# A change to a kernel

A Trainium2 kernel in raw Bass. Each change is traced through the code before it is run; then its result is given, and at the end why.

## The inputs

From the reference program:

~~~python
kernel_name = 'mk_recurrent_d1_jaxref_r8_e7a584'
_drawn_inputs = setup_inputs
def setup_inputs(seed: int=0):
    np.random.seed(seed)
    _w = jnp.asarray
    def _L0_attn_setup():
        import jax, jax.numpy as jnp
        import numpy as np
        DIM = 512
        N_HEADS = 32
        HEAD_DIM = DIM // N_HEADS
        key = jax.random.key(seed)
        k0, k1, k2, k3, k4 = jax.random.split(key, 5)
        B, T = (2, 256)
        x = jax.random.normal(k0, (B, T, DIM), dtype=jnp.float32)
        s = 1.0 / np.sqrt(DIM)
        wq = jax.random.normal(k1, (DIM, DIM), dtype=jnp.float32) * s
        wk = jax.random.normal(k2, (DIM, HEAD_DIM), dtype=jnp.float32) * s
        wv = jax.random.normal(k3, (DIM, HEAD_DIM), dtype=jnp.float32) * s
        wo = jax.random.normal(k4, (DIM, DIM), dtype=jnp.float32) * s
        return {'x': x, 'wq': wq, 'wk': wk, 'wv': wv, 'wo': wo}
    _L0_attn_in = _L0_attn_setup()
    def _L0_ffn_setup():
        import jax, jax.numpy as jnp
        import numpy as np
        THRESHOLD = 3.0
        def _ste_quant_rows(a):
            scale = jnp.max(jnp.abs(a), axis=-1, keepdims=True) / 127.0
            scale = jnp.maximum(scale, 1e-08)
            q = jnp.clip(jnp.round(a / scale), -127.0, 127.0) * scale
            return a + jax.lax.stop_gradient(q - a)
        def _linear8bit(x, W, b):
            col_max = jnp.max(jnp.abs(x), axis=tuple(range(x.ndim - 1)))
            outlier = col_max > THRESHOLD
            x_in = jnp.where(outlier, 0.0, x)
            x_out = jnp.where(outlier, x, 0.0)
            y = _ste_quant_rows(x_in) @ _ste_quant_rows(W).T
            y = y + x_out @ W.T + b
            return y
        key = jax.random.key(seed)
        k1, k2, k3, k4, k5 = jax.random.split(key, 5)
        dim1, dim2 = (512, 2048)
        x = jax.random.normal(k1, (4, 256, dim1), dtype=jnp.float32)
        W1 = jax.random.normal(k2, (dim2, dim1), dtype=jnp.float32) * 0.02
        b1 = jax.random.normal(k3, (dim2,), dtype=jnp.float32) * 0.01
        W2 = jax.random.normal(k4, (dim1, dim2), dtype=jnp.float32) * 0.02
        b2 = jax.random.normal(k5, (dim1,), dtype=jnp.float32) * 0.01
        return {'x': x, 'W1': W1, 'b1': b1, 'W2': W2, 'b2': b2}
    _L0_ffn_in = _L0_ffn_setup()
    _d = {'L0_attn_x': _L0_attn_in['x'], 'L0_attn_wq': _L0_attn_in['wq'], 'L0_attn_wk': _L0_attn_in['wk'], 'L0_attn_wv': _L0_attn_in['wv'], 'L0_attn_wo': _L0_attn_in['wo'], 'L0_ffn_W1': _L0_ffn_in['W1'], 'L0_ffn_b1': _L0_ffn_in['b1'], 'L0_ffn_W2': _L0_ffn_in['W2'], 'L0_ffn_b2': _L0_ffn_in['b2']}
    _x0 = _d['L0_attn_x']
    _d['L0_attn_x'] = jax.random.normal(jax.random.fold_in(jax.random.key(seed), 1), (4, 512, 512), dtype=_x0.dtype)
    del _x0
    return _d
def setup_inputs(seed=0):
    import zlib
    import numpy as np
    out = dict(_drawn_inputs(seed))
    spreads = {}
    factors = {'L0_ffn_b1': 64.0, 'L0_ffn_b2': 62.185}
    for name, (base, spread) in spreads.items():
        noise = np.random.default_rng([zlib.crc32(name.encode()), seed]).standard_normal(out[name].shape)
        drawn = base * np.exp(spread * noise) if base else spread * noise
        out[name] = jnp.asarray(drawn.astype(out[name].dtype))
    for name, factor in factors.items():
        out[name] = (out[name] * factor).astype(out[name].dtype)
    return out
~~~

## The kernel

This version passes the check below. Parts that the changes do not touch are left out, as marked.

~~~python
from contextlib import ExitStack
import concourse.bass as bass
from concourse import mybir
ALU = mybir.AluOpType
ACT = mybir.ActivationFunctionType
AX_X = mybir.AxisListType.X
F32 = mybir.dt.float32
F32R = mybir.dt.float32r
BF16 = mybir.dt.bfloat16
P = 128
BANK = 512
LN_EPS = 1e-5
# ... lines 13 to 17 left out
def block_layernorm_attention_ffn(nc, x, wq, wk, wv, wo, W1, b1, W2, b2, out):
    B, T, D = x.shape
    HD = wk.shape[1]
    H = D // HD
    F = W1.shape[0]
    N = B * T
    KT = D // P
    NT = N // P
    QT = T // P
    FT = F // P
# ... lines 28 to 30 left out
    assert T == BANK and D == BANK and HD == 16 and H * HD == D
    x_rows = x.rearrange("b t d -> (b t) d")
    out_rows = out.rearrange("b t d -> (b t) d")
    xn_d = nc.dram_tensor("xn_scratch", (N, D), F32, kind="Internal").ap()
    xe_d = nc.dram_tensor("xe_scratch", (N, D), F32, kind="Internal").ap()
    so_d = nc.dram_tensor("attn_scratch", (N, D), F32, kind="Internal").ap()
    SPILL = 7
    h_d = nc.dram_tensor("h_scratch", (SPILL, P, N), F32, kind="Internal").ap()
# ... lines 39 to 41 left out
    with ExitStack() as whole:
# ... lines 43 to 47 left out
        ps = whole.enter_context(nc.psum_tensor("ps", [P, 8, BANK], F32))
# ... lines 49 to 51 left out
        b1_col = sb("b1_col", [P, FT])
        big_h = sb("big_h", [P, KT, N], F32R)
        big_l = sb("big_l", [P, KT, N], F32R)
        w1_scale = sb("w1_scale", [P, FT])
# ... lines 56 to 71 left out
        def fill_spare(i):
            spare = slice(6 * HD, P)
# ... lines 74 to 86 left out
        xth = [sp_(f"xth{i}", [P, KT, BANK], F32R) for i in range(2)]
        xtl = [sp_(f"xtl{i}", [P, KT, BANK], F32R) for i in range(2)]
# ... lines 89 to 132 left out
        def stack_queries(sp, u):
            b, f = divmod(u, KT)
            tok = slice(T * b, T * (b + 1))
            for hp in range(NPAIR):
                src = slice(2 * HD * hp, 2 * HD * (hp + 1))
                for n, part in enumerate((big_h, big_l, big_h)):
# ... lines 139 to 150 left out
        a_at = {use: n for n, use in enumerate(a_order)}
        high_at = {use: n for n, use in enumerate(u for u in a_order if u[0] in ("t", "kv", "q"))}
# ... lines 153 to 156 left out
        def tiles_of(part):
            if part < 2:
                return slice(QT // 2 * part, QT // 2 * (part + 1))
            return slice(QT * (part - 1), QT * part)
        def rows_of(g):
            return slice(QT * (g % 2), QT * (g % 2 + 1))
        with nc.Block() as block:
# ... lines 164 to 196 left out
            def _(pool):
# ... lines 198 to 207 left out
                scale = float(HD) ** -0.5
                bands = []
                for p in range(2):
                    bands += [(p, HD * p, HD, scale), (p, 2 * HD + HD * p, HD, scale),
                              (2 + p, 4 * HD + HD * p, HD, scale),
# ... lines 213 to 226 left out
                def steps_along(tile, values):
                    step(nc.gpsimd.memset(tile[:, :], 0.0))
                    for t, v in enumerate(values):
# ... lines 230 to 253 left out
            def _(act):
# ... lines 255 to 258 left out
                def normalize(g):
                    act.wait_ge(s_sh, g + 1)
                    for i in range(QT * g, QT * (g + 1) if g else QT // 2):
                        rows = xa[:, i % (2 * QT), :]
                        nc.scalar.activation(rows, rows, ACT.Identity, bias=shift[:, i:i + 1],
                                             scale=rstd[:, i:i + 1]).then_inc(s_xn, 1)
# ... lines 265 to 303 left out
            def _(dve):
# ... lines 305 to 309 left out
                def layernorm(part):
# ... lines 311 to 324 left out
                    step(nc.vector.tensor_tensor(nt_[:, r], rstd[:, r], rstd[:, r], ALU.mult))
                    step(nc.vector.tensor_tensor(nt_[:, r], nt_[:, r], ve[:, r], ALU.mult))
                    step(nc.vector.tensor_scalar(nt_[:, r], nt_[:, r], -0.5, 1.5, ALU.mult, ALU.add))
                    step(nc.vector.tensor_tensor(rstd[:, r], rstd[:, r], nt_[:, r], ALU.mult))
                    if part != 1:
                        nc.vector.scalar_tensor_tensor(out=shift[:, r], in0=mv[:, r, 0], scalar=-1.0, in1=rstd[:, r],
                                                       op0=ALU.mult, op1=ALU.mult).then_inc(s_sh, 1)
                    else:
                        dve.wait_ge(s_xn, QT // 2)
                        for i in range(QT // 2, QT):
                            nc.vector.tensor_scalar(xa[:, i, :], xa[:, i, :], mv[:, i, 0:1], rstd[:, i:i + 1],
                                                    ALU.subtract, ALU.mult).then_inc(s_xn, 1)
# ... lines 337 to 349 left out
                for kind, g, k in a_order:
                    n = a_at[(kind, g, k)]
                    if kind == "t":
# ... lines 353 to 360 left out
                        if k == KT - 1:
                            if g + 1 < B:
                                layernorm(g + 2)
                            for j in range(KT):
                                nc.vector.tensor_reduce(colmax[:, j, g:g + 1], ps[:, a_at[("t", g, j)] % 8, :], AX_X,
                                                        ALU.max, apply_absolute_value=True).then_inc(s_paf, 1)
                    if kind == "kv":
# ... lines 368 to 373 left out
                        for p in range(2):
                            step(nc.vector.tensor_scalar(km[:, g, p, :], kvh, cols[:, p:p + 1], None,
                                                         ALU.mult))
                            ins = nc.vector.scalar_tensor_tensor(out=km[:, g, p, :], in0=kvl,
                                                                 scalar=cols[:, 2 + p:3 + p],
                                                                 in1=km[:, g, p, :].bitcast(F32),
                                                                 op0=ALU.mult, op1=ALU.add)
# ... lines 381 to 388 left out
                    if kind == "b1":
                        dve.wait_ge(s_pa, n + 1)
                        nc.vector.tensor_copy(b1_col[:, :], ps[:, n % 8, 0:FT]).then_inc(s_paf, 1)
                        dve.wait_ge(s_const, ALL_READY)
                        step(nc.vector.tensor_reduce(colm[:, :], colmax[:, :, :], AX_X, ALU.max))
                        step(nc.vector.tensor_scalar(magc[:, :], colm[:, :], THRESHOLD, MAGIC, ALU.is_le,
                                                     ALU.mult))
                        for c in range(KT):
                            last = nc.vector.tensor_scalar(diag[:, c, :], ident_b[:, :], magc[:, c:c + 1], None,
                                                           ALU.mult)
# ... lines 399 to 406 left out
            def _(pe):
# ... lines 408 to 423 left out
                for kind, g, k in a_order:
# ... lines 425 to 451 left out
                    if kind == "q":
                        c = slice(P * k, P * (k + 1))
# ... lines 454 to 552 left out
        def spread_over(windows):
            return {T0 + CH * w + at: (j, k) for j, (w, steps) in enumerate(windows) for k, at in enumerate(steps)}
# ... lines 555 to 567 left out
        def projected(g, after=0):
# ... lines 569 to 582 left out
        def tail_tile(g, after=0):
# ... lines 584 to 592 left out
        misc_at = {use: n for n, use in enumerate(misc)}
# ... lines 594 to 599 left out
        def group_of(kt):
            return next(n for n, kts in enumerate(GROUPS) if kt in kts)
        with nc.Block() as block:
# ... lines 603 to 609 left out
            def quantize_x(dve, i, part):
                if part == 0:
# ... lines 612 to 614 left out
                    nc.vector.tensor_reduce(xs[:, 0:1], xm[:, :], AX_X, ALU.max,
                                            apply_absolute_value=True).then_inc(s_xst, 1)
                if part == 1:
                    dve.wait_ge(s_xst, 3 * i + 1)
                    nc.vector.tensor_scalar(xs[:, 1:2], xs[:, 0:1], 1.0 / QMAX, SCALE_MIN, ALU.mult,
# ... lines 620 to 623 left out
                if part == 3:
                    dve.wait_ge(s_xst, 3 * i + 3)
                    nc.vector.scalar_tensor_tensor(out=xm[:, :], in0=xi[:, :], scalar=xs[:, 0:1],
                                                   in1=magic_row[:, :], op0=ALU.mult,
# ... lines 628 to 681 left out
            def _(pool):
# ... lines 683 to 685 left out
                for g in range(STEPS):
                    u = unit_at(g, XMASK_AT)
                    if u >= 0:
# ... lines 689 to 691 left out
                        nc.gpsimd.tensor_tensor(xm[:, :], xi[:, :], inlier_row[:, :],
                                                ALU.mult).then_inc(s_xm, 1)
# ... lines 694 to 703 left out
                    if u >= 0:
                        pool.wait_ge(s_d2, 3 * u + 2)
                        for p, t in ((0, ta), (1, tb)):
                            r = rec[:, p, :].rearrange("p (a o) -> p a o", o=1).broadcast_to([P, T // 32, HD])
                            nc.gpsimd.tensor_tensor(ta[:, :, HD * p:HD * (p + 1)], t[:, :, 0:HD], r,
                                                    ALU.mult).then_inc(s_nm, 1)
# ... lines 710 to 768 left out
            def _(dve):
# ... lines 770 to 796 left out
                for g in range(STEPS):
                    if g < CH * U:
# ... lines 799 to 812 left out
                        nc.vector.tensor_reduce(dst, src, AX_X, ALU.max).then_inc(s_red, 1)
# ... lines 814 to 830 left out
                    if unit_at(g, W1_SCALE_AT) == U - 1:
                        dve.wait_ge(s_w1n[0], 16)
                        nc.vector.tensor_reduce(w1_rec[:, 0:1], xi[:, :], AX_X, ALU.max,
                                                apply_absolute_value=True).then_inc(s_w1st, 1)
                        dve.wait_ge(s_w1st, 1)
                        nc.vector.tensor_scalar(w1_scale[:, 0:1], w1_rec[:, 0:1], 1.0 / QMAX, SCALE_MIN, ALU.mult,
                                                ALU.max).then_inc(s_w1st, 1)
                        dve.wait_ge(s_w1st, 2)
                        nc.vector.reciprocal(w1_rec[:, 1:2], w1_scale[:, 0:1]).then_inc(s_w1st, 1)
                        dve.wait_ge(s_w1st, 3)
                        nc.vector.scalar_tensor_tensor(out=w1t_0[:, :], in0=xi[:, :], scalar=w1_rec[:, 1:2],
                                                       in1=magic_row[:, :], op0=ALU.mult,
                                                       op1=ALU.add).then_inc(s_w1m, 1)
                    if unit_at(g, W2_SCALE_AT) == U - 1:
                        dve.wait_ge(s_w2p, 16)
                        nc.vector.tensor_reduce(cst[:, 2:3], probs[0][:, 0:F], AX_X, ALU.max,
                                                apply_absolute_value=True).then_inc(s_w2st, 1)
                        dve.wait_ge(s_w2st, 1)
                        nc.vector.tensor_scalar(w2_scale[:, 0:1], cst[:, 2:3], 1.0 / QMAX, SCALE_MIN, ALU.mult,
# ... lines 850 to 867 left out
            def _(pe):
                def max_piece(u, c):
# ... lines 870 to 878 left out
                    for qt, own, p0, npar in PIECES[m]:
                        rows = slice(0, P if own else 6 * HD)
                        keys = slice(P * qt, P * qt + P) if own else slice(0, P * qt)
# ... lines 882 to 924 left out
                def project(b, j, k):
# ... lines 926 to 931 left out
                    c = slice(P * j, P * (j + 1))
# ... lines 933 to 963 left out
                            pe.wait_ge(s_red, CH * U)
                        else:
                            pe.wait_ge(s_xlo, i - NMAX + 1)
                        for k in range(KT):
                            last = nc.tensor.transpose(ps[:, MAXB[i % NMAX], P * k:P * (k + 1)],
                                                       tail_rows[:, i % 2, P * k:P * (k + 1)], ident[:, :])
                        last.then_inc(s_tt, 1)
                    if unit_at(g, W1_TURN_AT) == U - 1:
                        pe.wait_ge(s_w1r, 1)
                        pe.wait_ge(s_exp, 2 * NB * U)
                        for k in range(KT):
                            last = nc.tensor.transpose(ps[:, STB[0], P * k:P * (k + 1)], w1t_0[:, P * k:P * (k + 1)],
                                                       ident[:, :])
                        last.then_inc(s_w1t, 1)
        attn_ctx.close()
        ffn = ExitStack()
        sf = sb_in(ffn)
        ON = FT - SPILL
        h_on = sf("h_on", [P, ON, N])
        absmax = sf("absmax", [P, N])
        magic2 = sf("magic2", [P, FT])
        am2 = sf("am2", [P, NT])
        h_scale = sf("h_scale", [P, NT])
        h_rec = sf("h_rec", [P, NT])
        w1n_0 = sf("w1n0", [P, D])
        w2n = sf("w2n", [P, F])
        habs = sf("habs", [P, N])
        one = ExitStack()
        s1 = sb_in(one)
        NC = N // BANK
        w1n = [w1n_0, s1("w1n1", [P, D])]
        w1t = [w1t_0, s1("w1t_second", [P, D])]
        w1h = [w1h_0, s1("w1_high_second", [P, KT, P], F32R)]
        w1l = [w1l_0, s1("w1_low_second", [P, KT, P], F32R)]
        w2e = [s1(f"w2e{i}", [P, D]) for i in range(2)]
        w1x = s1("w1_blocks", [P, D])
        hs = [s1(f"hs{i}", [P, N]) for i in range(2)]
# ... lines 1001 to 1007 stand in the diff
        s_w2ev = sem("w2_turned")
        s_w1k, s_w1x = s_x0[0:2], s_x0[2]
        s_w1u = sem("w1_turned")
        s_w2st_d = [sem(f"w2_stored{i}") for i in range(2)]
        s_hb = sem("h_full")
        s_he = sem("h_evicted")
        s_hst = [sem(f"h_stored{i}") for i in range(2)]
        s_cm = sem("feature_max_step")
        s_c2 = sem("feature_magic_ready")
        s_ab = sem("h_abs_ready")
        s_acc = sem("absmax_step")
        s_t2 = sem("absmax_transposed")
        HB, SQ = 4, 32
        def w2_pieces(f):
            return {0: (f,), 1: (f, f + 1), 2: (f + 1,), 3: ()}[f % KT]
        def late_x(f, c):
            return range(EARLY + 2 * c - 2, EARLY + 2 * c) if f == 0 and c in (1, 2) else ()
        aux = []
        for f in range(FT):
            for c in range(NC):
                aux += [("x", i) for i in late_x(f, c)]
                if c == 2 and f == 0:
                    aux.append(("w1", 1))
        aux_at = {use: n for n, use in enumerate(aux)}
        one.close()
        two = ExitStack()
        s2 = sb_in(two)
        HALF = N // 2
        rec_row, w2_row = w2n, w1n_0
        b2_row = s2("b2_row", [P, D])
        hq = [habs[:, HALF * i:HALF * (i + 1)] for i in range(2)]
        hl_ = [s2(f"hload{i}", [P, HALF]) for i in range(2)]
        w2f = [ob[:, i, :] for i in range(2)]
        yb2 = s2("yb2", [P, 4, D])
        LB = 3
        sob = [s2(f"sob{i}", [P, D]) for i in range(LB)]
        xb = [s2(f"xb{i}", [P, D]) for i in range(LB)]
# ... lines 1045 to 1056 left out
        load_at = {m: n for n, m in enumerate(loads)}
        s_b2 = sem("b2_loaded")
        s_sc = sem("token_scale_step")
        s_bc = sem("broadcast_full")
        s_rr = sem("broadcast_evicted")
        s_rm2 = sem("first_rows_scaled")
# ... lines 1063 to 1088 left out
        REC_BANK = (0, 1, 6, 7)
        def partners(i):
            if i < HT:
                return sob[i % LB][:, :], xb[i % LB][:, :]
            return h_on[:, i - HT, 0:D], h_on[:, i - HT, D:2 * D]
# ... lines 1094 to 1101 left out
        with nc.Block() as block:
            def abs_h(act, f):
# ... lines 1104 to 1106 left out
                nc.scalar.activation(habs[:, :], h_tile(f), ACT.Abs, scale=inl2[:, f:f + 1]).then_inc(s_ab, 1)
            def h_tile(f):
                return hs[f % 2][:, :] if f < SPILL else h_on[:, f - SPILL, :]
            @block.sync
            def _(sp):
# ... lines 1112 to 1149 left out
                for f in range(FT):
# ... lines 1151 to 1162 left out
                    if f < SPILL:
                        sp.wait_ge(s_he, NC * (f + 1))
                        sp.dma_start(h_d[f, :, :], hs[f % 2][:, :]).then_inc(s_hst[f % 2], 16)
                for i in range(2):
                    sp.wait_ge(s_w1k[i], X_LOADED + 16 * (FT - 2) // 2)
                    sp.wait_ge(s_hst[i], 16 * ((SPILL + 1 - i) // 2))
                def keep_w2(m):
                    sp.wait_ge(s_v4, m + 1)
                    for n, part in enumerate((w2h, w2l)):
                        sp.dma_start(w2p_d[m, n, :, :], part[m % RB].bitcast(F32)).then_inc(s_wk[m % 2], 16)
                def bring_w2(m):
                    round_multiplied(sp, m - RB)
                    sp.wait_ge(s_wk[m % 2], 32 * FT // 2)
                    for n, part in enumerate((w2h, w2l)):
                        sp.dma_start(part[m % RB].bitcast(F32), w2p_d[m - FT, n, :, :]).then_inc(s_wb[m % RB], 16)
                def load_h(n):
                    m = loads[n]
                    hf, kk = divmod(m, FT)
                    if n >= 2:
                        sp.wait_ge(s_q1, loads[n - 2])
                    sp.dma_start(hl_[n % 2][:, :], h_d[ORDER[kk], :, HALF * hf:HALF * (hf + 1)]
                                 ).then_inc(s_hl[n % 2], 16)
                def load_last(i):
                    if LB <= i < HT:
                        sp.wait_ge(s_z, i - LB + 1)
                    if i == HT:
                        sp.wait_ge(s_q1, FT + ON - 1)
                    loaded = s_sol[i % LB] if i < HT else s_late[i - HT]
                    so_to, x_to = partners(i)
                    sp.dma_start(so_to, so_d[P * i:P * (i + 1), :]).then_inc(loaded, 16)
                    sp.dma_start(x_to, x_rows[P * i:P * (i + 1), :]).then_inc(loaded, 16)
                def store(i):
                    if i == NT - 1:
                        sp.wait_ge(s_zl, 1)
                    else:
                        sp.wait_ge(s_z, i + 1)
                    sp.dma_start(out_rows[P * i:P * (i + 1), :], yb[i % HT]).then_inc(s_out[i % (HT // 2)], 16)
# ... lines 1200 to 1206 stand in the diff
                sp.dma_start(b2_row[:, :], b2.rearrange("(o n) -> o n", o=1).broadcast_to([P, D])).then_inc(s_b2, 16)
                for i in range(2):
                    sp.wait_ge(s_obs[i], 16 * (NT // 2 - 1))
                for i in range(LB):
                    load_last(i)
                for m in range(M2):
                    if m + 1 in load_at and load_at[m + 1] + 2 < len(loads):
                        load_h(load_at[m + 1] + 2)
                    if 2 <= m < FT - 2:
                        load_w2(m + 2)
                    if m < FT:
                        keep_w2(m)
                    if FT - 2 <= m < M2 - 2:
                        bring_w2(m + 2)
                    i = m - FT - 4
                    if 0 <= i < HT:
                        store(i)
                        if i + LB < HT:
                            load_last(i + LB)
                    if FT + ON <= m:
                        for i in range(HT + (m - FT - ON) * HT // SPILL, HT + (m - FT - ON + 1) * HT // SPILL):
                            load_last(i)
                for i in range(HT, NT):
                    store(i)
                for i in range(HT // 2):
                    sp.wait_ge(s_out[i], 32 * NT // HT)
            @block.gpsimd
            def _(pool):
                nc.gpsimd.memset(absmax[:, :], 0.0).then_inc(s_acc, 1)
                def round_w1(f):
                    pool.wait_ge(s_w1m, f + 1)
                    if f == 1:
                        nc.gpsimd.tensor_tensor(w1t[f % 2][:, :], w1t[f % 2][:, :], magic_row[:, :],
                                                ALU.subtract).then_inc(s_w1r, 1)
                    else:
                        nc.gpsimd.tensor_tensor(w1n[f % 2][:, :].rearrange("p (b k i) -> p k b i", b=HB, k=KT),
                                                w1t[f % 2][:, :].rearrange("p (k b i) -> p k b i", b=HB, k=KT),
# ... lines 1244 to 1258 left out
                def bias(i):
# ... lines 1260 to 1265 left out
                for i in range(HT):
                    bias(i)
                    if i:
                        residual(i - 1)
                for i in range(HT - 1, NT - 1):
                    residual(i)
            @block.scalar
            def _(act):
                def silu(i):
                    act.wait_ge(s_y2, i + 1)
                    nc.scalar.activation(scaled(i), scaled(i), ACT.Silu).then_inc(s_g, 1)
                def high_w2(m):
                    act.wait_ge(s_v2, m + 1)
                    if m >= RB:
                        round_multiplied(act, m - RB)
                        act.wait_ge(s_wk[m % 2], 32 * (m // 2))
                    nc.scalar.copy(w2h[m % RB], w2f[m % 2]).then_inc(s_v3, 1)
                def high_w1(f):
                    if f == 1:
                        n = aux_at[("w1", f)]
                        act.wait_ge(s_aux, n + 1)
                        dst = w1h[f % 2][:, :, :].rearrange("p k f -> p (k f)")
                        rows = ps[:, 4 + n % 4, :]
                    else:
                        act.wait_ge(s_w1x, X_LOADED + 16 * HB * (f - 1))
                        act.wait_ge(s_hb, NC * (f - 1))
                        dst = w1h[f % 2][:, :, :].rearrange("p k (a j) -> p k a j", a=HB)
                        rows = w1t[f % 2][:, :].rearrange("p (a k j) -> p k a j", a=HB, k=KT)
                    nc.scalar.copy(dst, rows).then_inc(s_w1hi, 1)
                def high_x(i):
                    n = aux_at[("x", i)]
                    act.wait_ge(s_aux, n + 1)
                    nc.scalar.copy(big_h[:, :, P * i:P * (i + 1)],
                                   ps[:, 4 + n % 4, :].rearrange("p (k t) -> p k t", k=KT)).then_inc(s_xh, 1)
                for f in range(FT):
                    for c in range(NC):
                        for i in late_x(f, c):
                            high_x(i)
                        act.wait_ge(s_hb, NC * f + c + 1)
                        if c == 0 and f == 1:
                            act.wait_ge(s_obt, 16 * len(TAIL_OUT))
                        if c == 0 and 2 <= f < SPILL:
# ... lines 1308 to 1315 stand in the diff
                            abs_h(act, f - 1)
                        if c == 2 and f == 0:
# ... lines 1318 to 1324 stand in the diff
                            nc.scalar.activation(last_abs[:, t], h_tile(f)[:, t], ACT.Abs).then_inc(s_ab, 1)
                act.wait_ge(s_bc, 1)
                nc.scalar.copy(w2_row[:, :], ps[:, 0, :]).then_inc(s_rr, 1)
                def copy_rec(g):
                    act.wait_ge(s_bc, g + 2)
                    nc.scalar.copy(rec_row[:, BANK * g:BANK * (g + 1)], ps[:, REC_BANK[g], :]).then_inc(s_rr, 1)
                def high_rows(c):
                    r = slice(BANK * c, BANK * (c + 1))
# ... lines 1333 to 1340 stand in the diff
                for m in range(M2):
                    if 1 < m < FT:
                        high_w2(m)
                    if m >= FT:
                        round_multiplied(act, m - RB)
                    if m:
                        act.wait_ge(s_q2, m)
                        nc.scalar.copy(hqh[m % RB], hq[m % 2]).then_inc(s_q3, 1)
                    if 0 <= m - FT - 2 < HT:
                        silu(m - FT - 2)
                for i in range(HT, NT):
                    silu(i)
            @block.vector
            def _(dve):
                def scale_w1(f):
                    dve.wait_ge(s_w1n[f % 2], 16 * (f // 2 + 1))
                    nc.vector.tensor_reduce(cst[:, 0:1], w1n[f % 2][:, :], AX_X, ALU.max,
                                            apply_absolute_value=True).then_inc(s_w1st, 1)
                    dve.wait_ge(s_w1st, 3 * f + 1)
                    nc.vector.tensor_scalar(w1_scale[:, f:f + 1], cst[:, 0:1], 1.0 / QMAX, SCALE_MIN, ALU.mult,
                                            ALU.max).then_inc(s_w1st, 1)
                    dve.wait_ge(s_w1st, 3 * f + 2)
                    nc.vector.reciprocal(cst[:, 1:2], w1_scale[:, f:f + 1]).then_inc(s_w1st, 1)
                    dve.wait_ge(s_w1st, 3 * f + 3)
                    if f == 2:
                        dve.wait_ge(s_w1t, 1)
                    if f > 2:
                        dve.wait_ge(s_w1lo, f - 1)
                    nc.vector.scalar_tensor_tensor(out=w1t[f % 2][:, :], in0=w1n[f % 2][:, :], scalar=cst[:, 1:2],
                                                   in1=magic_row[:, :], op0=ALU.mult, op1=ALU.add).then_inc(s_w1m, 1)
                def turn_w1(f):
                    dve.wait_ge(s_w1r, f + 1)
                    if f > 2:
                        dve.wait_ge(s_w1k[(f - 1) % 2], X_LOADED + 16 * ((f - 1) // 2))
                    nc.vector.transpose(w1x[:, :], w1n[f % 2][:, :]).then_inc(s_w1u, 1)
                def turn_w2(q):
                    j, part = divmod(q, KT)
# ... lines 1378 to 1394 left out
                def scale_w2(j):
                    dve.wait_ge(s_w2n, 16 * (j + 1))
                    if j:
                        nc.vector.tensor_reduce(cst[:, 2:3], w2n[:, :], AX_X, ALU.max,
                                                apply_absolute_value=True).then_inc(s_w2st, 1)
                        dve.wait_ge(s_w2st, 3 * j + 1)
                        nc.vector.tensor_scalar(w2_scale[:, j:j + 1], cst[:, 2:3], 1.0 / QMAX, SCALE_MIN, ALU.mult,
# ... lines 1402 to 1405 left out
                    nc.vector.tensor_scalar(w2n[:, :], w2n[:, :], cst[:, 3:4], None, ALU.mult).then_inc(s_w2s, 1)
                def feature_max(f):
                    dve.wait_ge(s_he, NC * (f + 1))
                    nc.vector.tensor_reduce(inl2[:, f:f + 1], h_tile(f), AX_X, ALU.max,
                                            apply_absolute_value=True).then_inc(s_cm, 1)
                    dve.wait_ge(s_cm, f + 1)
                    nc.vector.tensor_scalar(magic2[:, f:f + 1], inl2[:, f:f + 1], THRESHOLD, MAGIC, ALU.is_le,
                                            ALU.mult).then_inc(s_c2, 1)
# ... lines 1414 to 1419 left out
                def token_scales(g):
                    r = slice(QT * g, QT * (g + 1))
                    dve.wait_ge(s_t2, g + 1)
                    nc.vector.tensor_reduce(am2[:, r], ps[:, 4 + g, :].rearrange("p (j f) -> p j f", j=QT), AX_X,
                                            ALU.max).then_inc(s_sc, 1)
                    dve.wait_ge(s_sc, 3 * g + 1)
                    nc.vector.tensor_scalar(h_scale[:, r], am2[:, r], 1.0 / QMAX, SCALE_MIN, ALU.mult,
                                            ALU.max).then_inc(s_sc, 1)
                    dve.wait_ge(s_sc, 3 * g + 2)
                    nc.vector.reciprocal(h_rec[:, r], h_scale[:, r]).then_inc(s_sc, 1)
                def quantize_w2(m):
                    f = ORDER[m % FT]
                    dve.wait_ge(s_w2f[m % 2], 16 * (m // 2 + 1))
                    if m >= 2:
                        dve.wait_ge(s_v4, m - 1)
                    nc.vector.tensor_scalar(w2f[m % 2], w2f[m % 2], magic2[:, f:f + 1],
                                            magic2[:, f:f + 1], ALU.add, ALU.subtract).then_inc(s_v2, 1)
                def scale_h(m):
                    hf, kk = divmod(m, FT)
                    f = ORDER[kk]
                    t = slice(HALF * hf, HALF * (hf + 1))
                    if m in load_at:
                        n = load_at[m]
                        dve.wait_ge(s_hl[n % 2], 16 * (n // 2 + 1))
                        src = hl_[n % 2][:, :]
                    else:
                        src = h_on[:, f - SPILL, t]
                    if m == FT:
                        dve.wait_ge(s_rr, NC + 1)
                    if m == 2:
                        dve.wait_ge(s_r3, NC // 2)
                    if m > 2:
                        dve.wait_ge(s_q4, m - 2)
                    nc.vector.tensor_tensor(hq[m % 2], src, rec_row[:, t], ALU.mult).then_inc(s_q1, 1)
                def round_h(m):
                    f = ORDER[m % FT]
                    dve.wait_ge(s_q1, m)
                    nc.vector.tensor_scalar(hq[m % 2], hq[m % 2], magic2[:, f:f + 1],
                                            magic2[:, f:f + 1], ALU.add, ALU.subtract).then_inc(s_q2, 1)
                def low_w2(m):
                    dve.wait_ge(s_v3, m + 1)
                    nc.vector.tensor_tensor(w2l[m % RB], w2f[m % 2], w2h[m % RB].bitcast(F32),
                                            ALU.subtract).then_inc(s_v4, 1)
                def low_h(m):
                    dve.wait_ge(s_q3, m)
# ... lines 1465 to 1473 stand in the diff
                    nc.vector.tensor_scalar(hq[0][:, r], hq[0][:, r], magic2[:, SPILL:SPILL + 1],
                                            magic2[:, SPILL:SPILL + 1], ALU.add, ALU.subtract).then_inc(s_r1, 1)
                def low_rows(c):
                    dve.wait_ge(s_r2, c + 1)
                    r = slice(BANK * c, BANK * (c + 1))
                    nc.vector.tensor_tensor(hql[0][:, r], hq[0][:, r], hqh[0][:, r].bitcast(F32),
                                            ALU.subtract).then_inc(s_r3, 1)
                def take(i):
                    if i == 0:
                        dve.wait_ge(s_rr, NC + 1)
                    dve.wait_ge(s_sum, i + 1)
                    nc.vector.scalar_tensor_tensor(out=scaled(i), in0=ps[:, i % HT, :],
                                                   scalar=h_scale[:, i:i + 1], in1=w2_row[:, :],
                                                   op0=ALU.mult, op1=ALU.mult).then_inc(s_y1, 1)
                def add_bias(i):
                    dve.wait_ge(s_y1, i + 1)
                    nc.vector.tensor_tensor(scaled(i), scaled(i), b2_row[:, :], ALU.add).then_inc(s_y2, 1)
                def gate(i):
                    dve.wait_ge(s_g, i + 1)
                    if i < HT:
                        dve.wait_ge(s_sol[i % LB], 32 * (i // LB + 1))
                    else:
                        dve.wait_ge(s_late[i - HT], 32)
                        dve.wait_ge(s_out[i % (HT // 2)], 32)
                    nc.vector.tensor_tensor(yb[i % HT], scaled(i), partners(i)[0],
                                            ALU.mult).then_inc(s_gz, 1)
                scale_w1(1)
                for f in range(FT):
                    if f == 0:
                        for i in range(EARLY, NT):
                            low_x(i)
                        scale_w1(2)
                        low_w1(1)
                    if f and f + 2 < FT:
                        scale_w1(f + 2)
                    if f:
                        feature_max(f - 1)
                    if f + 2 < FT:
                        turn_w1(f + 2)
                    if f % KT == 0:
                        scale_w2(f // KT)
                    for q in w2_pieces(f):
                        turn_w2(q)
                    if f:
                        accumulate_max(f - 1)
                f = FT - 1
                def take_last(c):
                    t = slice(BANK * c, BANK * (c + 1))
                    dve.wait_ge(s_ab, f + c + 1)
                    nc.vector.scalar_tensor_tensor(out=absmax[:, t], in0=last_abs[:, t], scalar=inl2[:, f:f + 1],
# ... lines 1524 to 1539 stand in the diff
                                        ALU.is_le).then_inc(s_c2, 1)
                dve.wait_ge(s_c2, 2 * (f + 1))
# ... lines 1542 to 1550 stand in the diff
                low_rows(0)
                round_rows(1)
                take_last(3)
                token_scales(2)
                low_rows(1)
                token_scales(3)
                for m in range(M2):
                    if m + 1 < M2:
                        scale_h(m + 1)
                        if m == 1:
                            low_h(1)
                        round_h(m + 1)
                        if 0 < m < FT - 1:
                            quantize_w2(m + 1)
                    if 1 < m < FT:
                        low_w2(m)
                    if m > 1:
                        low_h(m)
                    if m == FT:
                        for i in range(HT):
                            take(i)
                    if 0 <= m - FT - 3 < HT:
                        gate(m - FT - 3)
                dve.wait_ge(s_b2, 16)
                take(HT)
                add_bias(HT)
                for i in range(HT + 1, NT):
                    take(i)
                    gate(i - 1)
                    add_bias(i)
                gate(NT - 1)
                dve.wait_ge(s_gz, NT)
                nc.vector.tensor_tensor(yb[HT - 1], yb[HT - 1], partners(NT - 1)[1], ALU.add).then_inc(s_zl, 1)
            @block.tensor
            def _(pe):
                def aux_bank(use):
                    n = aux_at[use]
                    if n >= 4:
                        kind, i = aux[n - 4]
                        pe.wait_ge({"x": s_xlo, "w1": s_w1lo}[kind], i + 1)
                    return ps[:, 4 + n % 4, :]
                def transpose_x(i):
                    dst = aux_bank(("x", i))
                    pe.wait_ge(s_xel[i - EARLY], 16)
                    for k in range(KT):
                        last = nc.tensor.transpose(dst[:, P * k:P * (k + 1)], xe[i - EARLY][:, P * k:P * (k + 1)],
                                                   ident[:, :])
                    last.then_inc(s_aux, 1)
                def transpose_w1(f):
                    dst = aux_bank(("w1", f))
                    pe.wait_ge(s_w1r, f + 1)
                    for k in range(KT):
                        last = nc.tensor.transpose(dst[:, P * k:P * (k + 1)], w1t[f % 2][:, P * k:P * (k + 1)],
                                                   ident[:, :])
                    last.then_inc(s_aux, 1)
                def spread(src, bank):
                    for j in range(QT):
                        last = nc.tensor.matmul(ps[:, bank, P * j:P * (j + 1)], src[:, j:j + 1].broadcast_to([P, P]),
                                                ident[:, :], start=True, stop=True)
                    last.then_inc(s_bc, 1)
                for f in range(FT):
                    pe.wait_ge(s_w1lo, f + 1)
                    for c in range(NC):
                        for i in late_x(f, c):
                            transpose_x(i)
                        if c == 2 and f == 0:
                            transpose_w1(1)
                        if f == 0:
                            pe.wait_ge(s_xlo, QT * (c + 1))
                        if f:
                            pe.wait_ge(s_he, NC * (f - 1) + c + 1)
                        t = slice(BANK * c, BANK * (c + 1))
                        dst = ps[:, c, :]
                        for k in range(KT):
                            nc.tensor.matmul(dst, w1h[f % 2][:, k, :], big_h[:, k, t], start=(k == 0), stop=False)
                            nc.tensor.matmul(dst, w1h[f % 2][:, k, :], big_l[:, k, t], start=False, stop=False)
# ... lines 1627 to 1633 stand in the diff
                def transpose_max(c):
                    pe.wait_ge(s_acc, FT + c + 1)
                    for j in range(QT):
                        t = BANK * c + P * j
                        last = nc.tensor.transpose(ps[:, 4 + c, P * j:P * (j + 1)], absmax[:, t:t + P], ident[:, :])
                    last.then_inc(s_t2, 1)
                transpose_max(0)
                transpose_max(1)
                def multiply(m, i):
                    kk = m % FT
                    t = slice(P * i, P * (i + 1))
                    nc.tensor.matmul(ps[:, i, :], hqh[m % RB][:, t], w2h[m % RB], start=(kk == 0), stop=False)
                    nc.tensor.matmul(ps[:, i, :], hqh[m % RB][:, t], w2l[m % RB], start=False, stop=False)
                    return nc.tensor.matmul(ps[:, i, :], hql[m % RB][:, t], w2h[m % RB], start=False,
                                            stop=(kk == FT - 1))
                def ready(m):
                    if m < FT:
                        pe.wait_ge(s_v4, m + 1)
                    else:
                        pe.wait_ge(s_wb[m % RB], 32 * (m // RB - FT // RB + 1))
                    pe.wait_ge(s_q4, m)
                def spread_scales(g):
                    pe.wait_ge(s_sc, 3 * g + 3)
                    spread(h_rec[:, QT * g:QT * (g + 1)], REC_BANK[g])
                pe.wait_ge(s_rr, 1)
                spread_scales(0)
                spread_scales(1)
                transpose_max(2)
                pe.wait_ge(s_v4, 1)
                for i in range(HT):
                    if i % QT == 0:
                        pe.wait_ge(s_r3, i // QT + 1)
                    if i == QT - 1:
                        transpose_max(3)
                    if i == QT:
                        spread_scales(2)
                        spread_scales(3)
                    if i in REC_BANK:
                        pe.wait_ge(s_rr, REC_BANK.index(i) + 2)
# ... lines 1673 to 1701 left out
def kernel(**inputs):
# ... lines 1703 to 1712 left out
    for i, (shape, dtype) in enumerate(_OUTS):
# ... lines 1714 to 1719 left out
~~~

## The check

Each version is built for the chip and then run in the instruction-level simulator with its race detector on. The run must end, and the outputs must be finite and agree with the reference within bounds. A version can fail by a data race, a semaphore race, a deadlock, NaN or inf, wrong values, a read of memory that it has not written, or a refusal by the build. The simulator fills memory that was never written with NaN and refuses most reads of bytes that still belong to an earlier tile. The race detector takes semaphore waits and drains, with what follows from them, as order. Queue order serves between TensorE's matmuls and transposes, except in the row-tile case below; on another engine it does not order a compute instruction's write after an earlier compute instruction's read, whatever the distance. It also counts as data races, when nothing orders them, two engines on one PSUM bank and 32-partition quadrant, reads included; two matmuls from different row tiles of one tiling mode into one bank and quadrant; and two Pool instructions in which different Q7 cores both read or both write the same 16 partitions, the cores being counted from each operand's start partition. A wait on an engine's compute instruction covers its earlier compute instructions. Most reads of SBUF or PSUM bytes last written under another tensor's name are refused, padding included.

## Change 1, to the kernel above

~~~diff
--- before.py
+++ after.py
@@ -1001,7 +1001,9 @@
         xe = [inlier_row[:, :]] + [hs[1][:, D * i:D * (i + 1)] for i in range(3)]
         last_abs = hs[0]
         inl2 = s1("inl2", [P, FT])
-        cmax = s1("cmax", [P, NC])
+        cmax = s1("cmax", [P, NC + 1])
+        LAST_PARTS = [slice(BANK * c, BANK * (c + 1)) for c in range(NC - 1)]
+        LAST_PARTS += [slice(N - BANK, N - BANK // 2), slice(N - BANK // 2, N)]
         s_w2n = sem("w2_loaded")
         s_w2s = sem("w2_scaled")
         s_aux = sem("aux_full")
@@ -1200,7 +1202,7 @@
                 load_w2(2)
                 load_w2(3)
                 sp.wait_ge(s_hb, NC * FT)
-                sp.wait_ge(s_he, NC * FT)
+                sp.wait_ge(s_he, NC * FT + 1)
                 sp.wait_ge(s_acc, FT + NC)
                 load_h(0)
                 load_h(1)
@@ -1308,8 +1310,11 @@
                             act.wait_ge(s_hst[f % 2], 16 * (f // 2))
                             act.wait_ge(s_cm, f - 1)
                             act.wait_ge(s_ab, f - 1)
-                        nc.scalar.activation(h_tile(f)[:, BANK * c:BANK * (c + 1)], ps[:, c, :], ACT.Identity,
-                                             bias=b1_col[:, f:f + 1], scale=w1_scale[:, f:f + 1]).then_inc(s_he, 1)
+                        for t in (LAST_PARTS[NC - 1:] if f == FT - 1 and c == NC - 1
+                                  else [slice(BANK * c, BANK * (c + 1))]):
+                            nc.scalar.activation(h_tile(f)[:, t], ps[:, c, t.start - BANK * c:t.stop - BANK * c],
+                                                 ACT.Identity, bias=b1_col[:, f:f + 1],
+                                                 scale=w1_scale[:, f:f + 1]).then_inc(s_he, 1)
                         if c == 1 and 2 <= f + 1 < FT:
                             high_w1(f + 1)
                         if c == (0 if f == FT - 1 else 1) and f:
@@ -1318,7 +1323,7 @@
                             high_w1(1)
                         if f == FT - 1:
                             t = slice(BANK * c, BANK * (c + 1))
-                            act.wait_ge(s_he, NC * f + c + 1)
+                            act.wait_ge(s_he, NC * f + c + 1 + (c == NC - 1))
                             if c == NC // 2:
                                 high_w2(0)
                                 high_w2(1)
@@ -1333,8 +1338,8 @@
                     act.wait_ge(s_r1, c + 1)
                     nc.scalar.copy(hqh[0][:, r], hq[0][:, r]).then_inc(s_r2, 1)
                 copy_rec(0)
+                high_rows(0)
                 copy_rec(1)
-                high_rows(0)
                 high_rows(1)
                 copy_rec(2)
                 copy_rec(3)
@@ -1465,9 +1470,10 @@
                     nc.vector.tensor_tensor(hql[m % RB], hq[m % 2], hqh[m % RB].bitcast(F32),
                                             ALU.subtract).then_inc(s_q4, 1)
                 def scale_rows(c):
-                    dve.wait_ge(s_rr, c + 2)
+                    dve.wait_ge(s_bc, c + 2)
                     r = slice(BANK * c, BANK * (c + 1))
-                    nc.vector.tensor_tensor(hq[0][:, r], h_on[:, 0, r], rec_row[:, r], ALU.mult).then_inc(s_rm2, 1)
+                    nc.vector.tensor_tensor(hq[0][:, r], h_on[:, 0, r], ps[:, REC_BANK[c], :],
+                                            ALU.mult).then_inc(s_rm2, 1)
                 def round_rows(c):
                     dve.wait_ge(s_rm2, c + 1)
                     r = slice(BANK * c, BANK * (c + 1))
@@ -1524,16 +1530,16 @@
                                                    in1=absmax[:, t], op0=ALU.mult, op1=ALU.max).then_inc(s_acc, 1)
                 quantize_w2(0)
                 quantize_w2(1)
-                for c in range(NC):
+                for c, t in enumerate(LAST_PARTS):
                     if c == NC - 1:
                         low_w2(0)
                         low_w2(1)
                     dve.wait_ge(s_he, NC * f + c + 1)
-                    nc.vector.tensor_reduce(cmax[:, c:c + 1], h_tile(f)[:, BANK * c:BANK * (c + 1)], AX_X,
+                    nc.vector.tensor_reduce(cmax[:, c:c + 1], h_tile(f)[:, t], AX_X,
                                             ALU.max, apply_absolute_value=True).then_inc(s_cm, 1)
-                dve.wait_ge(s_cm, f + NC)
+                dve.wait_ge(s_cm, f + NC + 1)
                 nc.vector.tensor_reduce(inl2[:, f:f + 1], cmax[:, :], AX_X, ALU.max).then_inc(s_cm, 1)
-                dve.wait_ge(s_cm, f + NC + 1)
+                dve.wait_ge(s_cm, f + NC + 2)
                 nc.vector.tensor_scalar(magic2[:, f:f + 1], inl2[:, f:f + 1], THRESHOLD, MAGIC, ALU.is_le,
                                         ALU.mult).then_inc(s_c2, 1)
                 nc.vector.tensor_scalar(inl2[:, f:f + 1], inl2[:, f:f + 1], THRESHOLD, None,
@@ -1542,9 +1548,9 @@
                 dve.wait_ge(s_acc, f + 1)
                 take_last(0)
                 take_last(1)
-                take_last(2)
                 token_scales(0)
                 token_scales(1)
+                take_last(2)
                 scale_rows(0)
                 round_rows(0)
                 scale_rows(1)
@@ -1627,7 +1633,7 @@
                             last = nc.tensor.matmul(dst, w1l[f % 2][:, k, :], big_h[:, k, t], start=False,
                                                     stop=(k == KT - 1))
                         last.then_inc(s_hb, 1)
-                pe.wait_ge(s_he, NC * FT)
+                pe.wait_ge(s_he, NC * FT + 1)
                 spread(w2_scale, 0)
                 for kind, i in aux[-4:]:
                     pe.wait_ge({"x": s_xlo, "w1": s_w1lo}[kind], i + 1)
~~~

### Trace

1. The hunks, in order.
- H1: `cmax` grows to [P, 5]; `LAST_PARTS` has five token slices.
- H2: SP's wait on `s_he` goes from 64 to 65.
- H3: ACT splits the eviction of (f=15, c=3) from bank 3 in two, which adds one `s_he` increment.
- H4: ACT's wait before the last `Abs` gets +1 at c=3.
- H5: ACT's order becomes `copy_rec(0)`, `high_rows(0)`, `copy_rec(1)`.
- H6: `scale_rows` waits on `s_bc` instead of `s_rr` and reads `ps[:, REC_BANK[c], :]` instead of `rec_row`.
- H7: DVE reduces five parts into `cmax`; the `s_cm` waits get +1.
- H8: `take_last(2)` moves after `token_scales(0)` and `token_scales(1)`.
- H9: PE's wait on `s_he` goes from 64 to 65.

2. Constants. B=4, T=512, N=2048, NT=16, QT=4, FT=16, NC=4, HALF=1024, `REC_BANK = (0, 1, 6, 7)`. `LAST_PARTS` is 0:512, 512:1024, 1024:1536, 1536:1792, 1792:2048.

3. `s_he` on ACT (H3, H4). Eviction (f, c) gives 4f+c+1: (0,0) gives 1, (7,2) gives 31, (15,2) gives 63. At (15,3), `LAST_PARTS[3:]` has two slices. The PSUM columns are 1536-1536 to 1792-1536 = 0:256, then 256:512, giving 64 and 65. Both are inside bank 3 and the shapes match the outputs. The wait before `Abs` is `NC * f + c + 1 + (c == NC - 1)`: 61, 62, 63, then 65. The `Abs` of 1536:2048 therefore follows both halves.

4. Other `s_he` waiters (H2, H9). SP and PE now wait for 65, the final value, so it is reachable and covers all evictions. PE's loop wait `NC * (f - 1) + c + 1` peaks at 60. `feature_max(f - 1)` peaks at 60, and SP's spill wait peaks at 28. All lie below the added increment and mean what they meant before.

5. `cmax` and `s_cm` (H1, H7). `feature_max(0..14)` leaves `s_cm` at 15. With f=15, DVE waits for `s_he` 61, 62, 63, 64, 65 at c=0..4. Part 3 (1536:1792) needs 64 and part 4 needs 65, so both match. The reduces write `cmax` columns 0..4, which takes `s_cm` to 20. The wait `f + NC + 1` = 20 covers all five writes before `cmax[:, :]` is read, so no column is unwritten. That reduce gives 21 = `f + NC + 2`. `low_w2(0)` and `low_w2(1)` still run once, at c=3. The growth is 4 bytes per partition.

6. `take_last(2)` moved (H8). Do the `s_acc` counts keep their meaning? The memset and 15 `accumulate_max` calls give 16, consistent with `dve.wait_ge(s_acc, f + 1)`. `take_last(0..3)` are still in index order, giving 17..20. `transpose_max(c)` waits for `FT + c + 1` = 17+c. `token_scales(0)` and `token_scales(1)` wait for `s_t2` 1 and 2, which need only 17 and 18. No cycle arises here.

7. Operand legality (H6). `tensor_tensor(hq[0][:, r], h_on[:, 0, r], ps[:, REC_BANK[c], :])` has one SBUF input and one fp32 PSUM input, both [128, 512]. The Trainium skill, page "PSUM — Partial Sum Buffer", lets VectorE take one tensor input from PSUM, so the build accepts this.

8. Is the new read ordered after its writer? `s_bc` is incremented by `spread`: `spread(w2_scale, 0)` gives 1, `spread_scales(0)` gives 2 (bank 0), `spread_scales(1)` gives 3 (bank 1), then 4 and 5. `scale_rows(0)` waits for 2 and `scale_rows(1)` for 3. Each read follows the four matmuls that fill its bank under the name `ps`. This read-after-write is closed by `dve.wait_ge(s_bc, c + 2)`.

9. Who else is on bank 0 at `s_bc` = 2? `copy_rec(0)` does `act.wait_ge(s_bc, g + 2)`, then `nc.scalar.copy(rec_row[...], ps[:, REC_BANK[g], :])`. That is ACT reading bank 0 on all 128 partitions, released by the same value as DVE's read. Before the change, `dve.wait_ge(s_rr, c + 2)` placed `scale_rows` after the copy, and it read SBUF.
- Is DVE's read ordered after ACT's copy? DVE's preceding waits are `s_ab` ≤ 18, `s_t2` ≤ 2, `s_sc` ≤ 5, `s_acc`, `s_c2` and `s_bc` 2. The `s_ab` increments come from `Abs` instructions earlier on ACT than the copy. PE waited only for `s_rr` 1, the `w2_row` copy, before `spread_scales(0)`. Nothing reaches `s_rr` 2.
- Is ACT's copy ordered after DVE's read? `copy_rec(0)` waits only on `s_bc` 2. That derives from `s_sc` 3, from `token_scales(0)`, which is earlier on DVE than `scale_rows(0)`.
- Neither direction is ordered. The check counts two engines on one bank and quadrant as a race, reads included. The same skill page reports that a ScalarE read against a VectorE read on one bank and quadrant collides and returns wrong data. This is a data race on bank 0.

10. Bank 1 and the reorder (H5). ACT now runs `copy_rec(0)`, then `high_rows(0)` (waits `s_r1` 1, from `round_rows(0)`), then `copy_rec(1)` (waits `s_bc` 3). So `copy_rec(1)` follows `round_rows(0)` but not `scale_rows(1)`, which is next on DVE and waits only for `s_bc` 3. `low_rows(0)`, which waits on `s_r2`, comes after `scale_rows(1)`. ACT and DVE read bank 1 unordered, a second race of the same kind.

11. Later overwrite of banks 0 and 1 by `multiply(0, i)`. PE waits `s_r3` 1 at i=0. `low_rows(0)` follows `scale_rows(0)` and `scale_rows(1)` on DVE, and a wait covers the engine's earlier instructions. ACT's copies are covered by `s_rr` 2 and 3 through `REC_BANK.index(i) + 2`. Both write-after-read pairs are ordered.

12. Deadlock before the race? PE: `s_he` 65, spread, `transpose_max(0)`, `transpose_max(1)`, `s_rr` 1, `spread_scales(0)` (needs `s_sc` 3), `spread_scales(1)` (needs 6). DVE supplies these in `token_scales(0)` and `token_scales(1)`. `take_last(2)` needs `s_ab` 18, which ACT gives before it waits on `s_bc`. `high_rows(0)` needs `round_rows(0)`, which needs only `s_bc` 2. PE's wait for `s_rr` 3 at i=1 needs `copy_rec(1)`, which needs only `s_r1` 1 and `s_bc` 3. Every wait is met, and the run reaches step 9's accesses.

13. The dropped `s_rr` wait also bears on `scale_h(1)`, which reads `rec_row[:, 0:1024]`. Its chain on DVE includes `low_rows(1)`, waiting `s_r2` 2 from `high_rows(1)`, which follows `copy_rec(0)` and `copy_rec(1)` on ACT. That read stays ordered.

14. Weighing. The split eviction and the `s_he`, `s_cm` and `s_acc` counts are consistent, the new operand is legal, and no cycle appears. The pair `copy_rec(0)` on ACT and `scale_rows(0)` on DVE has no ordering on any schedule, since both hang on `s_bc` ≥ 2 alone; it is met first. The pair on bank 1 follows. The forecast is a data race, reported as a PSUM bank conflict between ScalarE and VectorE on bank 0.

Verdict before the run: it fails with a data race (chance of passing: 4 in 100).

### Result

The version failed with a data race.

~~~text
PsumBankConflict: PSUM bank conflict (core 0): Activation READ(ps) and the earlier DVE READ(ps) both use PSUM bank 0, partitions 0-31, and nothing orders them: the earlier instruction is DVE instruction #942 and engine Activation is only synchronized with DVE instructions through #937.
Prior Instruction I-8627 : DVE TensorTensor wait:S[broadcast_full]>=2 out=[dt.float32@habs_set:[[2048, 128], [1, 512]]] in=[dt.float32@h_on_set:[[18432, 128], [1, 512]], dt.float32@ps_set:[[4096, 128], [1, 512]]] op=AluOpType.mult  update:S[first_rows_scaled]++1
Current Instruction I-8030 : ACT TensorCopy wait:S[broadcast_full]>=2 out=[dt.float32@w2n_set:[[2048, 128], [1, 512]]] in=[dt.float32@ps_set:[[4096, 128], [1, 512]]]  update:S[broadcast_evicted]++1
~~~

## Trying a fix

Step 9 found this: I-8030 is `copy_rec(0)`, I-8627 `scale_rows(0)`, both released by `broadcast_full` 2; Activation knows DVE through #937, not #942. Step 10's bank 1 pair needs the same cure. Making `copy_rec` wait for `s_rm2` keeps the direct PSUM read.

~~~diff
--- before.py
+++ after.py
@@ -1333,4 +1333,6 @@
                 def copy_rec(g):
                     act.wait_ge(s_bc, g + 2)
+                    if g < NC // 2:
+                        act.wait_ge(s_rm2, g + 1)
                     nc.scalar.copy(rec_row[:, BANK * g:BANK * (g + 1)], ps[:, REC_BANK[g], :]).then_inc(s_rr, 1)
                 def high_rows(c):
~~~

`scale_rows(c)` raises `s_rm2` to c+1, so both copies follow DVE's reads of banks 0 and 1. No cycle appears: `scale_rows(0)` and `scale_rows(1)` need only `s_bc` 2 and 3 and precede `low_rows(0)`, DVE's first wait on `s_r2`. `copy_rec(2)` and `copy_rec(3)` have no paired DVE read. The remaining risk is a second fault hidden behind the first, perhaps in an alias set up in left-out lines; the printed counts suggest none. Chance of passing: 88 in 100.

The patched version passed the check.

The run confirms that both copies can wait for the reads of `scale_rows` without deadlock; the patched version was not run on a chip. The patch cures the fault. It gives up that `copy_rec(0)` and `copy_rec(1)` may start before DVE has read their banks. The bank 1 wait was not tested alone.

## Why change 1 failed

The deciding rule is that two engines on one bank and 32-partition quadrant count as a data race when nothing orders them, reads included; the check states it, and the Trainium skill, page "PSUM — Partial Sum Buffer", says that two engines may not use one bank and quadrant at once, reads included. Before the change, `scale_rows` read `rec_row` in SBUF after `dve.wait_ge(s_rr, c + 2)`. A run on a chip would go wrong if the reads overlap in time: that page reports a collision error, and that colliding readers mostly get wrong data.

The trace in hindsight. Step 9 decided it. Its list of DVE's preceding waits is incomplete: it leaves out, among others, `s_he` 65 and `s_v3` 2, which ACT also raises. Those ACT instructions come before `copy_rec(0)`, so the pair stays unordered. Step 10's bank 1 race follows from the code, though the message did not report it; it is absent from the patched version, where `copy_rec(1)` waits for `s_rm2` 2. Step 4's list of `s_he` waiters and step 6's count of 16 on `s_acc` rested in part on left-out lines without saying so. The patched version keeps those counts, which settles them for the simulator.

To carry over. When a change makes an engine read or write a PSUM bank, list every other engine that touches that bank in the same 32-partition quadrants, readers included. Check that waits, directly or through a chain, order the accesses of each two engines against each other, since both waiting on the matmul's semaphore does not.
